# A change to a kernel

A Trainium2 kernel in raw Bass. Each change is traced through the code before it is run; then its result is given, and at the end why.

## The inputs

From the reference program:

~~~python
kernel_name = 'mk_adj_seq_d1_adj_r2_d04b78'
~~~

The reference program's inputs, by name, type and shape:

~~~text
x: float32 [2048, 256]
adj: int32 [2048, 2048]
L0_gnn_Wq: float32 [256, 256]
L0_gnn_bq: float32 [256]
L0_gnn_Wk: float32 [256, 256]
L0_gnn_bk: float32 [256]
L0_gnn_Wv: float32 [256, 256]
L0_gnn_bv: float32 [256]
L0_gnn_Wo: float32 [256, 256]
L0_gnn_bo: float32 [256]
L0_gnn_W1: float32 [1024, 256]
L0_gnn_b1: float32 [1024]
L0_gnn_W2: float32 [256, 1024]
L0_gnn_b2: float32 [256]
L0_gnn_ln1_g: float32 [256]
L0_gnn_ln1_b: float32 [256]
L0_gnn_ln2_g: float32 [256]
L0_gnn_ln2_b: float32 [256]
~~~

## The kernel

This version passes the check below. Parts that the changes do not touch are left out, as marked.

~~~python
from contextlib import ExitStack
import concourse.bass as bass
from concourse import mybir
F32 = mybir.dt.float32
F16 = mybir.dt.float16
BF16 = mybir.dt.bfloat16
I32 = mybir.dt.int32
ALU = mybir.AluOpType
ACT = mybir.ActivationFunctionType
AX = mybir.AxisListType
P = 128
N = 2048
D = 256
H = 8
DK = D // H
FF = 1024
T = N // P
KD = D // P
FB = FF // P
SLOTS = 8
LIST = 16
QUARTER = N // 4
SELF = SLOTS
VIRT = SLOTS + 1
ALLS = SLOTS + 2
SCALE = 1.0 / float(DK) ** 0.5
EPS = 1e-5
MASKED = -1e30
VCOLS = D + 2 * H + 1
BIAS = 5 * D
ADJ_RING = 4
CODE_RING = 4
LAG = 5
OUT_LAG = 6
def build(nc, x, x_t, adj, w_kvq, bias_row, w_o, w_1, b_1, w_2, ln_rows, ln1_columns, out):
    kv_table = nc.dram_tensor("kv_table", (N, 2 * D), F32).ap()
    with ExitStack() as ctx:
        def sb(name, shape, dt=F32):
            return ctx.enter_context(nc.sbuf_tensor(name, shape, dt))
        def sem(name):
            return ctx.enter_context(nc.semaphore(name))
# ... lines 42 to 49 left out
        ones = sb("ones", [P, P])
# ... lines 51 to 53 left out
        before = sb("before", [P, P])
# ... lines 55 to 57 left out
        kv = sb("kv", [P, T, 2 * D])
# ... lines 59 to 61 left out
        count = sb("count", [P, T])
        xt = sb("xt", [P, ADJ_RING, KD, P])
        adj_ring = sb("adj_ring", [P, ADJ_RING, N], I32)
# ... lines 65 to 67 left out
        gath = sb("gath", [P, 2, SLOTS, 2 * D])
        idx_ring = sb("idx_ring", [P, 2, SLOTS], I32)
# ... lines 70 to 84 left out
        small = sb("small", [P, 8, T])
# ... lines 86 to 98 left out
        coded = pv[:].rearrange("p u s d -> p (u s d)")[:, 0:CODE_RING * N // 2].bitcast(F16).rearrange("p (r n) -> p r n", n=N)
        onehot16 = adj_ring[:, 0, 0:N // 2].bitcast(F16).rearrange("p (t n) -> p t n", t=T)
        onehot = adj_ring[:, 1].bitcast(F32).rearrange("p (t n) -> p t n", t=T)
# ... lines 102 to 117 left out
        psum = ctx.enter_context(nc.psum_tensor("psum", [P, 8, 512], F32))
        bank = [psum[:, b] for b in range(8)]
# ... lines 120 to 125 left out
        gathered = [sem(f"gathered{i}") for i in range(2)]
# ... lines 127 to 131 left out
        kv_product = sem("kv_product")
        q_product = sem("q_product")
        kv_stored = sem("kv_stored")
        q_stored = sem("q_stored")
        table_written = sem("table_written")
        diag_cleared = sem("diag_cleared")
        mask_cast = sem("mask_cast")
        coded_ready = sem("coded_ready")
        cands_ready = sem("cands_ready")
# ... lines 141 to 151 left out
        onehot16_ready = sem("onehot16_ready")
        onehot_ready = sem("onehot_ready")
        listed_count = sem("listed_count")
        misses_ready = sem("misses_ready")
        misses_summed = sem("misses_summed")
        flag_ready = sem("flag_ready")
        idx_staged = sem("idx_staged")
        vlist_product = sem("vlist_product")
        vq_product = sem("vq_product")
        vidx_ready = sem("vidx_ready")
        v_step = sem("v_step")
# ... lines 163 to 212 left out
        def wait(eng, s, value):
            if not isinstance(value, int) or value > 0:
                eng.wait_ge(s, value)
        def wait_alone(eng, s, value):
            eng.wait_ge(s, value)
            eng.sem_inc(passed, 1)
        def steps(eng, step):
            for t in range(0, OUT_LAG):
                step(t, t % 2)
            with eng.Fori(OUT_LAG // 2, T // 2) as g:
                t = g * 2
                step(t, 0)
                step(t + 1, 1)
            for t in range(T, T + OUT_LAG):
                step(t, t % 2)
        def on(t, lag):
            return not isinstance(t, int) or 0 <= t - lag < T
        def both_ways(eng, fast, dense):
            eng.wait_ge(flag_ready, 1)
            flag = eng.value_load(flag_i[0:1, 0:1], min_val=0, max_val=1)
            with eng.If(flag < 1):
                fast()
            with eng.Else():
                dense()
        @block.sync
        def _(sp):
            sp.dma_start(wkvq[:], w_kvq.rearrange("(k p) n -> p k n", p=P)).then_inc(weights_in, 16)
            sp.wait_ge(bias_zeroed, 1)
            for r in range(3):
                sp.dma_start(b_raw[32 * r:32 * r + 1, :], bias_row).then_inc(biases_in, 16)
            for r in range(ADJ_RING):
                sp.dma_start(adj_ring[:, r], adj[bass.ts(r, P), :]).then_inc(adj_in[r], 16)
                sp.dma_start(xt[:, r], x_t[r].rearrange("p (k n) -> p k n", k=KD)).then_inc(xt_in[r], 16)
            with sp.Fori(1, T // ADJ_RING) as g:
                i = g * ADJ_RING
                for r in range(ADJ_RING):
                    sp.wait_ge(mask_cast, i + (r + 1 - ADJ_RING))
                    sp.dma_start(adj_ring[:, r], adj[bass.ds((i + r) * P, P), :]).then_inc(adj_in[r], 16)
                    sp.wait_ge(q_product, i + (r + 1 - ADJ_RING))
                    sp.dma_start(xt[:, r], x_t[bass.ds(i + r, 1)].rearrange("t p (k n) -> p (t k) n", k=KD)).then_inc(xt_in[r], 16)
            sp.dma_start(wo[:], w_o.rearrange("(k p) n -> p k n", p=P)).then_inc(late_weights_in, 16)
            sp.dma_start(w1[:], w_1.rearrange("(k p) n -> p k n", p=P)).then_inc(late_weights_in, 16)
            sp.dma_start(w2[:], w_2.rearrange("(k p) n -> p k n", p=P)).then_inc(late_weights_in, 16)
            sp.dma_start(b1[:], b_1).then_inc(late_weights_in, 16)
            sp.dma_start(ln1_cols[:], ln1_columns).then_inc(late_weights_in, 16)
            for r in range(4):
                sp.dma_start(ln[:, r], ln_rows[r:r + 1, :].to_broadcast([P, D])).then_inc(late_weights_in, 16)
            def step(t, u, dense):
                if on(t, 0):
                    wait(sp, r1_ready, t - 1)
                    sp.dma_start(xr[:, u], x[bass.ds(t * P, P), :]).then_inc(xr_in[u], 16)
                    if dense:
                        if isinstance(t, int) and t == 0:
                            sp.wait_ge(vlist_product, 1)
                        wait(sp, d_mask_step, 2 * t)
                        sp.dma_start(adj_ring[:, 0], adj[bass.ds(t * P, P), :]).then_inc(dense_adj_in, 16)
                if on(t, OUT_LAG):
                    sp.wait_ge(out_ready, t - (OUT_LAG - 1))
                    sp.dma_start(out[bass.ds((t - OUT_LAG) * P, P), :], outs[:, u]).then_inc(stored[u], 16)
            both_ways(sp, lambda: steps(sp, lambda t, u: step(t, u, False)),
                      lambda: steps(sp, lambda t, u: step(t, u, True)))
            for u in range(2):
                sp.wait_ge(stored[u], 16 * T // 2)
        @block.gpsimd
        def _(pool):
            nc.gpsimd.memset(b_raw, 0.0).then_inc(bias_zeroed, 1)
            nc.gpsimd.memset(not_eye_i[:], 1).then_inc(pool_consts, 1)
            nc.gpsimd.memset(ones[:], 1.0).then_inc(pool_consts, 1)
            nc.gpsimd.memset(ones_bf[:], 1.0).then_inc(pool_consts, 1)
            nc.gpsimd.memset(eye[:], 0.0).then_inc(pool_consts, 1)
            nc.gpsimd.memset(minus_half[:], -0.5).then_inc(pool_consts, 1)
            nc.gpsimd.memset(table_end[:], float(N)).then_inc(pool_consts, 1)
            nc.gpsimd.iota(lists[:, :, LIST], [[-P, T]], base=N, channel_multiplier=-1,
                           allow_small_or_imprecise_dtypes=True).then_inc(pool_consts, 1)
            pool.wait_ge(pool_consts, 7)
            nc.gpsimd.affine_select(out=not_eye_i[:], in_=not_eye_i[:], compare_op=ALU.not_equal, fill=0.0,
                                    base=0, pattern=[[-1, P]], channel_multiplier=1).then_inc(pool_consts, 1)
            nc.gpsimd.iota(col_no[:], [[-1, N]], base=N, channel_multiplier=0,
                           allow_small_or_imprecise_dtypes=True).then_inc(pool_consts, 1)
            nc.gpsimd.affine_select(out=not_eye[:], in_=ones[:], compare_op=ALU.not_equal, fill=0.0,
                                    base=0, pattern=[[-1, P]], channel_multiplier=1).then_inc(pool_consts, 1)
            nc.gpsimd.affine_select(out=eye[:], in_=eye[:], compare_op=ALU.not_equal, fill=1.0,
                                    base=0, pattern=[[-1, P]], channel_multiplier=1).then_inc(pool_consts, 1)
            nc.gpsimd.affine_select(out=before[:], in_=ones[:], compare_op=ALU.is_gt, fill=0.0,
                                    base=0, pattern=[[1, P]], channel_multiplier=-1).then_inc(pool_consts, 1)
            pool.wait_ge(pool_consts, 12)
            def clear_diagonal(i, r):
                pool.wait_ge(adj_in[r], i * (16 // ADJ_RING) + 16)
                blk = adj_ring[:, r, bass.ds((i + r) * P, P)]
                nc.gpsimd.tensor_tensor(blk, blk, not_eye_i[:], ALU.mult).then_inc(diag_cleared, 1)
            for r in range(ADJ_RING):
                clear_diagonal(0, r)
            pool.wait_ge(bias_step, 6)
            nc.gpsimd.memset(gath[:].rearrange("p u s d -> p (u s d)"), 0.0).then_inc(gath_zeroed, 1)
            with pool.Fori(1, T // ADJ_RING) as g:
                for r in range(ADJ_RING):
                    clear_diagonal(g * ADJ_RING, r)
            for h in range(2):
                pool.wait_ge(mask_cast, T - 1 + h)
                nc.gpsimd.memset(adj_ring[:, 2 + h].bitcast(F32), 0.0).then_inc(gath_v_zeroed, 1)
            pool.wait_ge(table_written, 16 * T)
            pool.wait_ge(gath_zeroed, 1)
            def rows_of(ix, dst, done, slots=range(SLOTS)):
                for s in slots:
                    pool.indirect_dma_start(dst[:, s, :], None, kv_table,
                                            bass.IndirectOffsetOnAxis(ap=ix[:, s:s + 1], axis=0),
                                            bounds_check=N - 1, oob_is_err=False).then_inc(done, 16)
            def gather(t, u):
                wait_alone(pool, idx_staged, t + 1)
                if not isinstance(t, int) or t > 1:
                    wait_alone(pool, pv_ready, t - 1)
                rows_of(idx_ring[:, u], gath[:, u], gathered[u])
            def rstd(t, u, mv, res, mv_sem, var_sem, res_sem):
                wait_alone(pool, mv_sem, t + 1)
                nc.gpsimd.tensor_scalar(res[:, u, 0:1], mv[:, u, 1:2], EPS, None, ALU.add).then_inc(var_sem, 1)
                pool.wait_ge(var_sem, t + 1)
                nc.gpsimd.tensor_tensor(res[:, u, 1:2], res[:, u, 0:1], minus_half[:], ALU.pow).then_inc(res_sem, 1)
            def keep(t, u):
                row = h1keep[:, t % 4] if isinstance(t, int) else h1keep[:, bass.ds(t % 4, 1)].rearrange("p a n -> p (a n)")
                if not isinstance(t, int) or t > 3:
                    wait_alone(pool, r2_ready, t - 3)
                wait_alone(pool, normed, t + 1)
                nc.gpsimd.tensor_tensor(row, xn[:, u], ln[:, 0], ALU.mult).then_inc(h1_scaled, 1)
                wait_alone(pool, h1_scaled, t + 1)
                nc.gpsimd.tensor_tensor(row, row, ln[:, 1], ALU.add).then_inc(h1_kept, 1)
            def step(t, u, dense):
                if not dense and (not isinstance(t, int) or 1 <= t < T - 1):
                    gather(t + 1, 1 - u)
                if on(t, 2):
                    keep(t - 2, u)
                if on(t, 1):
                    rstd(t - 1, 1 - u, mv1, rstd1, mv1_ready, var1_ready, rstd1_ready)
                if on(t, LAG):
                    rstd(t - LAG, 1 - u, mv2, rstd2, mv2_ready, var2_ready, rstd2_ready)
            gather(0, 0)
            wait_alone(pool, idx_staged, 2)
            rows_of(idx_ring[:, 1], gath[:, 1], gathered[1], range(SLOTS // 2))
            pool.wait_ge(gath_v_zeroed, 2)
            pool.wait_ge(vidx_ready, 1)
            rows_of(vidx[:], gath_v, v_gathered)
            rows_of(idx_ring[:, 1], gath[:, 1], gathered[1], range(SLOTS // 2, SLOTS))
            def fast():
                for t in range(0, OUT_LAG):
                    step(t, t % 2, False)
                with pool.Fori(OUT_LAG // 2, (T - 2) // 2) as g:
                    t = g * 2
                    step(t, 0, False)
                    step(t + 1, 1, False)
                for t in range(T - 2, T + OUT_LAG):
                    step(t, t % 2, False)
            both_ways(pool, fast, lambda: steps(pool, lambda t, u: step(t, u, True)))
        @block.tensor
        def _(pe):
            mm, tr = nc.tensor.matmul, nc.tensor.transpose
            def bias(dst, first, at):
                mm(dst, ones_bf[0:96, :], bias_parts[:, at:at + dst.shape[-1]], start=first, stop=False)
            pe.wait_ge(weights_in, 16)
            pe.wait_ge(pool_consts, 12)
            pe.wait_ge(bias_step, 6)
            with pe.Fori(0, T // ADJ_RING) as g:
                i = g * ADJ_RING
                for r in range(ADJ_RING):
                    b = r % 2
                    pe.wait_ge(xt_in[r], i * (16 // ADJ_RING) + 16)
                    pe.wait_ge(kv_stored, i + (r + 1))
                    bias(bank[b], True, 0)
                    for k in range(KD):
                        last = mm(bank[b], xt[:, r, k], wkvq[:, k, 0:2 * D], start=False, stop=k == KD - 1)
                    last.then_inc(kv_product, 1)
                    pe.wait_ge(q_stored, i + (r + 1))
                    bias(bank[2 + b][:, 0:D], True, 2 * D)
                    for k in range(KD):
                        last = mm(bank[2 + b][:, 0:D], xt[:, r, k], wkvq[:, k, 2 * D:3 * D], start=False, stop=k == KD - 1)
                    last.then_inc(q_product, 1)
            pe.wait_ge(overflow_marked, 1)
            mm(bank[7][0:T, 0:P], small[:, 0], ones[:], start=True, stop=True).then_inc(totals_summed, 1)
            mm(bank[6][:, 0:T], before[:], small[:, 0], start=True, stop=False)
            pe.wait_ge(totals_copied, 1)
            mm(bank[6][:, 0:T], vdata[0:T, 0:P], before[0:T, 0:T], start=False, stop=True).then_inc(places_summed, 1)
            pe.wait_ge(onehot16_ready, 1)
            for t in range(T):
                last = mm(bank[5][:, 0:SLOTS + 1], onehot16[:, t], lists[:, t, SLOTS:LIST + 1], start=t == 0, stop=t == T - 1)
            last.then_inc(vlist_product, 1)
            pe.wait_ge(misses_ready, 2)
            mm(bank[4][0:1, 0:2], ones[:, 0:1], small[:, 4, 0:2], start=True, stop=True).then_inc(misses_summed, 1)
            def post(t, u, first=None):
                if on(t, 1):
                    pe.wait_ge(pv_ready, t)
                    if first and on(t, 0):
                        first(t, u)
                    wait(pe, ctx_copied, t - 1)
                    for k in range(KD):
                        for s in range(ALLS):
                            last = mm(bank[1][:, bass.ts(k, P)], pv[:, 1 - u, s, bass.ts(k, P)], eye[:],
                                      start=k == 0 and s == 0, stop=s == ALLS - 1, skip_group_check=True)
                    last.then_inc(ctx_summed, 1)
                if on(t, 1):
                    pe.wait_ge(ctx_copied, t)
                    wait(pe, r1_ready, t - 1)
                    bias(bank[2][:, 0:D], True, 3 * D)
                    for k in range(KD):
                        last = mm(bank[2][:, 0:D], ctx_t[:, k], wo[:, k], start=False, stop=k == KD - 1)
                    last.then_inc(wo_done, 1)
                if u == 1 and on(t, 3):
                    pe.wait_ge(h1_copied, t - 1)
                    for g in range(FB // 2):
                        wait(pe, relu_done, 2 * (t - 3) + g - 1)
                        for j in range(2):
                            for k in range(KD):
                                f = 2 * g + j
                                last = mm(bank[4 + g % 2][:, bass.ts(j, 2 * P)], w1[:, k, bass.ts(f, P)],
                                          h1_t[:, k].rearrange("p a b -> p (a b)"),
                                          start=k == 0 and j == 0, stop=k == KD - 1, skip_group_check=True)
                        last.then_inc(ff1_ready, 1)
                if u == 0 and on(t, 4):
                    pe.wait_ge(relu_done, 2 * (t - 4) + FB // 2)
                    for v in range(2):
                        wait(pe, r2_ready, t - 5 + v)
                        bias(bank[6 + v][:, 0:D], True, 4 * D)
                        for f in range(FB):
                            last = mm(bank[6 + v][:, 0:D], hid[:, f, v], w2[:, f], start=False, stop=f == FB - 1)
                        last.then_inc(ff2_done, 1)
                if on(t, 1):
                    pe.wait_ge(normed, t)
                    wait(pe, h1_copied, t - 1)
                    for k in range(KD):
                        last = tr(bank[3][:, bass.ts(k, P)], xn[:, 1 - u, bass.ts(k, P)], eye[:])
                    last.then_inc(h1_turned, 1)
            def fetch_virtual(t, u):
                pe.wait_ge(turned_ready, t + 1)
                wait(pe, pv_ready, t)
                mm(bank[0][:, 0:VCOLS], turned[:, u], vdata[:], start=True, stop=True).then_inc(merged, 1)
            def fast():
                pe.wait_ge(onehot_ready, 1)
                for t in range(T):
                    last = mm(bank[4][:, 0:D], onehot[:, t], q[:, t], start=t == 0, stop=t == T - 1)
                last.then_inc(vq_product, 1)
                pe.wait_ge(v_done, 1)
                fetch_virtual(0, 0)
                steps(pe, lambda t, u: post(t, u, fetch_virtual))
            def dense():
                def heads(t):
                    if not isinstance(t, int) or t > 1:
                        wait_alone(pe, ctx_copied, t - 1)
                    with pe.Fori(0, H) as h:
                        n = t * H + h
                        k0, m0 = n * 10, n * 14
                        pe.wait_ge(d_staged, k0 + 1)
                        tr(bank[1][0:DK, 0:P], d_q, eye[:]).then_inc(d_product, 1)
                        for c in range(4):
                            pe.wait_ge(d_staged, k0 + 2 + c)
                            for j in range(4):
                                last = tr(bank[1][0:DK, bass.ts(j, P)], d_k[:, 4 * c + j], eye[:])
                            last.then_inc(d_product, 1)
                            pe.wait_ge(d_staged, k0 + 3 + c)
                            mm(bank[0], d_qt, d_t[0:DK], start=True, stop=True).then_inc(d_product, 1)
                        pe.wait_ge(d_exp, n + 1)
                        for c in range(4):
                            if c:
                                pe.wait_ge(d_staged, k0 + 6 + c)
                            for j in range(4):
                                last = tr(bank[1][:, bass.ts(j, P)], d_p[:, bass.ts(4 * c + j, P)], eye[:])
                            last.then_inc(d_product, 1)
                            pe.wait_ge(d_staged, k0 + 7 + c)
                            for j in range(4):
                                m = 4 * c + j
                                last = mm(bank[0][:, 0:DK], d_t[:, bass.ts(j, P)],
                                          kv[:, m, bass.ds(h * DK + D, DK)], start=m == 0, stop=m == T - 1)
                        last.then_inc(d_product, 1)
                def step(t, u):
                    if on(t, 0):
                        heads(t)
                    post(t, u)
                steps(pe, step)
            pe.wait_ge(late_weights_in, 16 * 9)
            both_ways(pe, fast, dense)
        @block.scalar
        def _(act):
            af = nc.scalar.activation
            with act.Fori(0, T // ADJ_RING) as g:
                i = g * ADJ_RING
                for pair in range(0, ADJ_RING, 2):
                    for u in range(2):
                        t, r = i + (pair + u), pair + u
                        act.wait_ge(diag_cleared, t + 1)
                        act.wait_ge(cands_ready, t + 1)
                        af(coded[:, r], adj_ring[:, r], ACT.Sign, accum_out=count[:, bass.ds(t, 1)]).then_inc(mask_cast, 1)
                    for u in range(2):
                        t = i + (pair + u)
                        kv_rows = kv[:, bass.ds(t, 1)].rearrange("p a n -> p (a n)")
                        act.wait_ge(kv_product, t + 1)
                        af(kv_rows, bank[u], ACT.Copy).then_inc(kv_stored, 1)
                        act.wait_ge(q_product, t + 1)
                        af(q[:, bass.ds(t, 1)].rearrange("p a n -> p (a n)"), bank[2 + u][:, 0:D], ACT.Copy).then_inc(q_stored, 1)
                        act.wait_ge(kv_stored, t + 3)
                        act.dma_start(kv_table[bass.ds(t * P, P), :], kv_rows).then_inc(table_written, 16)
            def index(dst, codes, done):
                af(dst, codes, ACT.Identity, bias=table_end[:, 0:1], scale=-1.0).then_inc(done, 1)
            def stage_idx(t, u):
                wait(act, gathered[u], (t - u) * (SLOTS * 8))
                src = lists[:, t, 0:SLOTS] if isinstance(t, int) else lists[:, bass.ds(t, 1), 0:SLOTS].rearrange("p a s -> p (a s)")
                index(idx_ring[:, u], src, idx_staged)
            act.wait_ge(lists_done, 1)
            stage_idx(0, 0)
            stage_idx(1, 1)
            act.wait_ge(vlist_product, 1)
            index(vidx[:], bank[5][:, 0:SLOTS], vidx_ready)
            def ctx_copy(t, u):
                act.wait_ge(ctx_summed, t + 1)
                wait(act, wo_done, t)
                af(ctx_t[:].rearrange("p a b -> p (a b)"), bank[1][:, 0:D], ACT.Copy).then_inc(ctx_copied, 1)
            def relus(t):
                for g in range(FB // 2):
                    act.wait_ge(ff1_ready, 2 * (t - 3) + g + 1)
                    if g == 0:
                        wait(act, ff2_done, t - 3)
                    for j in range(2):
                        f = 2 * g + j
                        last = af(hid[:, f].rearrange("p a b -> p (a b)"), bank[4 + g % 2][:, bass.ts(j, 2 * P)],
                                  ACT.Relu, bias=b1[:, f:f + 1])
                    last.then_inc(relu_done, 1)
            def h1_copy(t, u):
                act.wait_ge(h1_turned, t + 1)
                wait(act, ff1_ready, 2 * (t - u))
                for k in range(KD):
                    last = af(h1_t[:, k, u], bank[3][:, bass.ts(k, P)], ACT.Identity,
                              bias=ln1_cols[:, KD + k:KD + k + 1], scale=ln1_cols[:, k:k + 1])
                last.then_inc(h1_copied, 1)
            def post(t, u):
                if u == 1 and on(t, 3):
                    relus(t)
                if on(t, 1):
                    h1_copy(t - 1, 1 - u)
            def fast():
                act.wait_ge(onehot16_ready, 1)
                af(onehot.rearrange("p t n -> p (t n)"), onehot16.rearrange("p t n -> p (t n)"), ACT.Copy).then_inc(onehot_ready, 1)
                act.wait_ge(v_shifted, 1)
                af(ex[:, 0:SLOTS].rearrange("p s h -> p (s h)"), sc[:, 1, 0:SLOTS].rearrange("p s h -> p (s h)"),
                   ACT.Exp, scale=SCALE).then_inc(v_exp, 1)
                def step(t, u):
                    if on(t, 1):
                        ctx_copy(t - 1, 1 - u)
                    if on(t, 0):
                        act.wait_ge(shifted, t + 1)
                        af(ex[:].rearrange("p s h -> p (s h)"), sc[:, u].rearrange("p s h -> p (s h)"),
                           ACT.Exp, scale=SCALE).then_inc(exp_done, 1)
                    if not isinstance(t, int) or t < T - 2:
                        stage_idx(t + 2, u)
                    post(t, u)
                for t in range(0, OUT_LAG):
                    step(t, t % 2)
                with act.Fori(OUT_LAG // 2, (T - 2) // 2) as g:
                    t = g * 2
                    step(t, 0)
                    step(t + 1, 1)
                for t in range(T - 2, T + OUT_LAG):
                    step(t, t % 2)
            def dense():
                def step(t, u):
                    if on(t, 0):
                        with act.Fori(0, H) as h:
                            act.wait_ge(d_max, t * H + h + 1)
                            af(d_p, d_sc, ACT.Exp, bias=mx[:, 0:1], scale=SCALE, accum_out=lsum[:, 0:1]).then_inc(d_exp, 1)
                    if on(t, 1):
                        ctx_copy(t - 1, 1 - u)
                    post(t, u)
                steps(act, step)
            act.wait_ge(late_weights_in, 16 * 9)
            both_ways(act, fast, dense)
        @block.vector
        def _(dve):
            v = nc.vector
            v.memset(small[:, 7, 1:2], 0.0).then_inc(kv_stored, 2)
            v.memset(small[:, 7, 2:3], 0.0).then_inc(q_stored, 2)
            v.memset(small[:, 7, 3:4], 0.0).then_inc(cands_ready, CODE_RING)
            dve.wait_ge(biases_in, 48)
            v.tensor_copy(b_hi, b_raw).then_inc(bias_step, 1)
# ... lines 590 to 596 left out
            v.tensor_tensor(bias_parts[64:96, :], b_rest[64:96], b_mid[64:96], ALU.subtract).then_inc(bias_step, 1)
            def first_8(i, pair, u):
                wait_alone(dve, cands_ready, i + (u + 1 + CODE_RING))
                v.max(top[:, u, 0:8], cand[:, pair + u]).then_inc(tops_ready, 1)
            def without_them(i, pair, u):
                wait_alone(dve, tops_ready, i + (u + 1))
                v.match_replace(cand_rest[:, u], top[:, u, 0:8], cand[:, pair + u], 0.0).then_inc(rest_ready, 1)
            def second_8(i, u):
                wait_alone(dve, rest_ready, i + (u + 1))
                v.max(top[:, u, 8:16], cand_rest[:, u]).then_inc(listed, 1)
            def keep_lists(i):
                dve.wait_ge(listed, i + 2)
                v.tensor_copy(lists[:, bass.ds(i, 2), 0:LIST], top[:]).then_inc(lists_done, 1)
            def code(i, pair, u):
                dve.wait_ge(mask_cast, i + (u + 1))
                v.tensor_tensor(coded[:, pair + u], coded[:, pair + u], col_no[:], ALU.mult).then_inc(coded_ready, 1)
            def candidates(pair, u, c):
                return v.max(cand[:, pair + u, bass.ts(c, 8)], coded[:, pair + u, bass.ts(c, QUARTER)])
            def scan(i, pair, others):
                code(i, pair, 0)
                code(i, pair, 1)
                wait_alone(dve, coded_ready, i + 1)
                for c in range(4):
                    last = candidates(pair, 0, c)
                    if c == 3:
                        last.then_inc(cands_ready, 1)
                    if others and c < 2:
                        first_8(i - 2, 2 - pair, c)
# ... lines 625 to 627 left out
                for c in range(4):
                    last = candidates(pair, 1, c)
                    if c == 3:
                        last.then_inc(cands_ready, 1)
                    if others and c < 2:
                        second_8(i - 2, c)
# ... lines 634 to 649 left out
            dve.wait_ge(lists_done, T // 2)
            v.tensor_scalar(small[:, 0], lists[:, :, SLOTS], 0.0, None, ALU.is_gt).then_inc(overflow_marked, 1)
            v.tensor_scalar(small[:, 6], lists[:, :, SLOTS], 0.0, -1.0, ALU.is_gt, ALU.mult).then_inc(overflow_marked, 1)
            present = prod[:, 0, 0:T * LIST].rearrange("p (t s) -> p t s", s=LIST)
            v.tensor_scalar(present, lists[:, :, 0:LIST], 0.0, None, ALU.is_gt).then_inc(listed_count, 1)
            dve.wait_ge(totals_summed, 1)
            v.tensor_copy(vdata[0:T, 0:P], bank[7][0:T, 0:P]).then_inc(totals_copied, 1)
            dve.wait_ge(listed_count, 1)
            v.tensor_reduce(small[:, 1], present, AX.X, ALU.add).then_inc(listed_count, 1)
            v.tensor_reduce(small[:, 4, 1:2], small[:, 0], AX.X, ALU.add).then_inc(misses_ready, 1)
            dve.wait_ge(places_summed, 1)
            dve.wait_ge(overflow_marked, 2)
            v.scalar_tensor_tensor(out=small[:, 3], in0=bank[6][:, 0:T], scalar=float(N), in1=small[:, 6],
                                   op0=ALU.subtract, op1=ALU.mult).then_inc(place_ready, 1)
            dve.wait_ge(place_ready, 1)
            v.tensor_tensor(onehot16, col_no[:, 0:P].unsqueeze(1).to_broadcast([P, T, P]),
                            small[:, 3].unsqueeze(2).to_broadcast([P, T, P]), ALU.is_equal).then_inc(onehot16_ready, 1)
            dve.wait_ge(listed_count, 2)
            v.tensor_tensor(small[:, 2], count[:], small[:, 1], ALU.not_equal).then_inc(listed_count, 1)
            dve.wait_ge(listed_count, 3)
            v.tensor_reduce(small[:, 4, 0:1], small[:, 2], AX.X, ALU.add).then_inc(misses_ready, 1)
            v.tensor_scalar(mask[:], lists[:, :, 0:SLOTS], 0.0, MASKED, ALU.is_equal, ALU.mult).then_inc(v_step, 1)
            dve.wait_ge(misses_summed, 1)
            v.tensor_scalar(small[0:1, 5, 0:1], bank[4][0:1, 0:1], 0.0, None, ALU.is_gt).then_inc(v_step, 1)
            v.tensor_scalar(small[0:1, 5, 1:2], bank[4][0:1, 1:2], float(P), None, ALU.is_gt).then_inc(v_step, 1)
            dve.wait_ge(v_step, 3)
            v.tensor_tensor(flag_i[:], small[0:1, 5, 0:1], small[0:1, 5, 1:2], ALU.max).then_inc(flag_ready, 1)
            def ln1_add(t, u):
                dve.wait_ge(wo_done, t + 1)
                dve.wait_ge(xr_in[u], (t - u) * 8 + 16)
                v.tensor_tensor(r1[:, u], bank[2][:, 0:D], xr[:, u], ALU.add).then_inc(r1_ready, 1)
            def ln1_stats(t, u):
                dve.wait_ge(r1_ready, t + 1)
                v.bn_stats(stats[:, 0], r1[:, u]).then_inc(stats1, 1)
            def ln1_mean(t, u):
                wait_alone(dve, stats1, t + 1)
                v.bn_aggr(mv1[:, u], stats[:, 0]).then_inc(mv1_ready, 1)
            def ln1_norm(t, u):
                dve.wait_ge(rstd1_ready, t + 1)
                wait(dve, h1_turned, t - 1)
                wait(dve, h1_scaled, t - 1)
                v.tensor_scalar(xn[:, u], r1[:, u], mv1[:, u, 0:1], rstd1[:, u, 1:2], ALU.subtract, ALU.mult).then_inc(normed, 1)
            def ln2_add(t, u):
                row = h1keep[:, t % 4] if isinstance(t, int) else h1keep[:, bass.ds(t % 4, 1)].rearrange("p a n -> p (a n)")
                dve.wait_ge(ff2_done, t + 1)
                dve.wait_ge(h1_kept, t + 1)
                v.tensor_tensor(r2[:, u], bank[6 + u][:, 0:D], row, ALU.add).then_inc(r2_ready, 1)
            def ln2_stats(t, u):
                dve.wait_ge(r2_ready, t + 1)
                v.bn_stats(stats[:, 1], r2[:, u]).then_inc(stats2, 1)
            def ln2_mean(t, u):
                wait_alone(dve, stats2, t + 1)
                v.bn_aggr(mv2[:, u], stats[:, 1]).then_inc(mv2_ready, 1)
            def ln2_half(t, u):
                dve.wait_ge(rstd2_ready, t + 1)
                wait(dve, out_ready, t)
                v.scalar_tensor_tensor(out=lntmp[:], in0=r2[:, u], scalar=mv2[:, u, 0:1], in1=ln[:, 2],
                                       op0=ALU.subtract, op1=ALU.mult).then_inc(half2, 1)
            def ln2_out(t, u):
                wait(dve, stored[u], (t - u) * 8)
                dve.wait_ge(half2, t + 1)
                v.scalar_tensor_tensor(out=outs[:, u], in0=lntmp[:], scalar=rstd2[:, u, 1:2], in1=ln[:, 3],
                                       op0=ALU.mult, op1=ALU.add).then_inc(out_ready, 1)
            def turn(t, u):
                wait(dve, merged, t - 1)
                src = col_no[:, bass.ts(t, P)] if isinstance(t, int) else col_no[:, bass.ds(t * P, P)]
                v.tensor_scalar(turned[:, u], src, vlist[:, SLOTS:SLOTS + 1], None, ALU.is_equal).then_inc(turned_ready, 1)
            def tile_of(a, t, *rest):
                if isinstance(t, int):
                    return a[(slice(None), t) + rest]
                return a[(slice(None), bass.ds(t, 1)) + rest].rearrange("p a n -> p (a n)")
            def products(t, u):
                dve.wait_ge(gathered[u], (t - u) * (SLOTS * 8) + 16 * SLOTS)
                qt = tile_of(q, t)
                v.tensor_tensor(prod[:, SELF], qt, tile_of(kv, t, slice(0, D)), ALU.mult)
                v.tensor_tensor(prod[:, 0:SLOTS], gath[:, u, :, 0:D], qt.unsqueeze(1).to_broadcast([P, SLOTS, D]), ALU.mult).then_inc(prods_ready, 1)
            def scores(t, u):
                dve.wait_ge(prods_ready, t + 1)
                v.tensor_reduce(sc[:, u, 0:SLOTS + 1].rearrange("p s h -> p (s h)"),
                                prod[:].rearrange("p s (h d) -> p (s h) d", d=DK), AX.X, ALU.add).then_inc(scores_ready, 1)
            def virtual_absent(t, u):
                dve.wait_ge(merged, t + 1)
                v.tensor_scalar(absent[:], bank[0][:, VCOLS - 1:VCOLS], -MASKED, MASKED, ALU.mult, ALU.add).then_inc(absent_ready, 1)
            def virtual_max(t, u):
                dve.wait_ge(absent_ready, t + 1)
                v.tensor_scalar(sc[:, u, VIRT], bank[0][:, D:D + H], absent[:, 0:1], None, ALU.add).then_inc(masked_scores, 1)
            def mask_scores(t, u):
                dve.wait_ge(scores_ready, t + 1)
                v.tensor_tensor(sc[:, u, 0:SLOTS], sc[:, u, 0:SLOTS],
                                tile_of(mask, t).unsqueeze(2).to_broadcast([P, SLOTS, H]), ALU.add).then_inc(masked_scores, 1)
            def maximum(t, u):
                dve.wait_ge(masked_scores, t * 2 + 2)
                v.tensor_reduce(mx[:], sc[:, u].rearrange("p s h -> p h s"), AX.X, ALU.max).then_inc(max_ready, 1)
            def shift(t, u):
                dve.wait_ge(max_ready, t + 1)
                v.tensor_tensor(sc[:, u], sc[:, u], mx[:].unsqueeze(1).to_broadcast([P, ALLS, H]), ALU.subtract).then_inc(shifted, 1)
            def virtual_sum(t, u):
                dve.wait_ge(exp_done, t + 1)
                v.tensor_tensor(ex[:, VIRT], ex[:, VIRT], bank[0][:, D + H:D + 2 * H], ALU.mult).then_inc(virtual_scaled, 1)
            def sums(t, u):
                dve.wait_ge(virtual_scaled, t + 1)
                v.tensor_reduce(lsum[:], ex[:].rearrange("p s h -> p h s"), AX.X, ALU.add).then_inc(sums_ready, 1)
            def inverse(t, u):
                dve.wait_ge(sums_ready, t + 1)
                v.reciprocal(rinv[:], lsum[:]).then_inc(inverse_ready, 1)
            def weights(t, u):
                dve.wait_ge(inverse_ready, t + 1)
                v.tensor_tensor(wts[:], ex[:], rinv[:].unsqueeze(1).to_broadcast([P, ALLS, H]), ALU.mult).then_inc(weights_ready, 1)
# ... lines 758 to 767 left out
            def step(t, u):
                w = 1 - u
                now, ln1, ln2, ln2_end = on(t, 0), on(t, 1), on(t, LAG), on(t, OUT_LAG)
                if not isinstance(t, int) or t < T - 1:
                    turn(t + 1, w)
                if not isinstance(t, int) or 0 < t < T:
                    products(t, u)
                    scores(t, u)
                if now:
                    virtual_absent(t, u)
                    mask_scores(t, u)
                if ln2:
                    ln2_add(t - LAG, w)
                if now:
                    virtual_max(t, u)
                if ln2:
                    ln2_stats(t - LAG, w)
                if now:
                    maximum(t, u)
                if ln2:
                    ln2_mean(t - LAG, w)
                if ln2_end:
                    ln2_half(t - OUT_LAG, u)
                if now:
                    shift(t, u)
                if ln2_end:
                    ln2_out(t - OUT_LAG, u)
                if now:
                    virtual_sum(t, u)
                if ln1:
                    ln1_add(t - 1, w)
                if now:
                    sums(t, u)
                if ln1:
                    ln1_stats(t - 1, w)
                if now:
                    inverse(t, u)
                if ln1:
                    ln1_mean(t - 1, w)
                if now:
                    weights(t, u)
                    weigh(t, u)
                if ln1:
                    ln1_norm(t - 1, w)
            def fast():
                dve.wait_ge(vidx_ready, 1)
                v.tensor_copy(vlist[:], bank[5][:, 0:SLOTS + 1]).then_inc(v_step, 1)
                dve.wait_ge(v_step, 4)
                v.tensor_scalar(vmask[:], vlist[:, 0:SLOTS], 0.0, MASKED, ALU.is_equal, ALU.mult).then_inc(v_step, 1)
                turn(0, 0)
                dve.wait_ge(vq_product, 1)
                v.tensor_copy(vq[:], bank[4][:, 0:D]).then_inc(v_step, 1)
                products(0, 0)
                scores(0, 0)
                vsc = sc[:, 1, 0:SLOTS]
                dve.wait_ge(v_gathered, 16 * SLOTS)
                dve.wait_ge(v_step, 6)
                dve.wait_ge(scores_ready, 1)
                v.tensor_tensor(prod[:, 0:SLOTS], gath_v[:, :, 0:D], vq[:].unsqueeze(1).to_broadcast([P, SLOTS, D]), ALU.mult).then_inc(v_step, 1)
                dve.wait_ge(v_step, 7)
                v.tensor_reduce(vsc.rearrange("p s h -> p (s h)"),
                                prod[:, 0:SLOTS].rearrange("p s (h d) -> p (s h) d", d=DK), AX.X, ALU.add).then_inc(v_step, 1)
                dve.wait_ge(v_step, 8)
                v.tensor_tensor(vsc, vsc, vmask[:].unsqueeze(2).to_broadcast([P, SLOTS, H]), ALU.add).then_inc(v_step, 1)
                dve.wait_ge(v_step, 9)
                v.tensor_reduce(vdata[:, D:D + H], vsc.rearrange("p s h -> p h s"), AX.X, ALU.max).then_inc(v_step, 1)
                dve.wait_ge(v_step, 10)
                v.tensor_tensor(vsc, vsc, vdata[:, D:D + H].unsqueeze(1).to_broadcast([P, SLOTS, H]), ALU.subtract).then_inc(v_shifted, 1)
                v.memset(vdata[:, VCOLS - 1:VCOLS], 1.0).then_inc(v_step, 1)
                dve.wait_ge(v_exp, 1)
                v.tensor_reduce(vdata[:, D + H:D + 2 * H], ex[:, 0:SLOTS].rearrange("p s h -> p h s"), AX.X, ALU.add).then_inc(v_step, 1)
                dve.wait_ge(v_step, 12)
                v.reciprocal(rinv[:], vdata[:, D + H:D + 2 * H]).then_inc(v_step, 1)
                dve.wait_ge(v_step, 13)
                v.tensor_tensor(wts[:, 0:SLOTS], ex[:, 0:SLOTS], rinv[:].unsqueeze(1).to_broadcast([P, SLOTS, H]), ALU.mult).then_inc(v_step, 1)
                dve.wait_ge(v_step, 14)
                v.tensor_tensor(pv[:, 0, 0:SLOTS].rearrange("p s (h d) -> p s h d", d=DK),
                                gath_v[:, :, D:2 * D].rearrange("p s (h d) -> p s h d", d=DK),
                                wts[:, 0:SLOTS].unsqueeze(3).to_broadcast([P, SLOTS, H, DK]), ALU.mult).then_inc(v_step, 1)
                dve.wait_ge(v_step, 15)
                v.tensor_reduce(vdata[:, 0:D], pv[:, 0, 0:SLOTS].rearrange("p s d -> p d s"), AX.X, ALU.add).then_inc(v_done, 1)
                for t in range(0, OUT_LAG):
                    step(t, t % 2)
                with dve.Fori(OUT_LAG // 2, (T - 2) // 2) as g:
                    t = g * 2
                    step(t, 0)
                    step(t + 1, 1)
                for t in range(T - 2, T + OUT_LAG):
                    step(t, t % 2)
            def dense():
                dve.wait_ge(v_gathered, 16 * SLOTS)
                v.memset(pv[:].rearrange("p u s d -> p (u s d)"), 0.0).then_inc(v_step, 1)
                dve.wait_ge(v_step, 4)
                def attend(t, u):
                    dve.wait_ge(dense_adj_in, t * 16 + 16)
                    v.tensor_scalar(d_mask, adj_ring[:, 0], 0.0, MASKED, ALU.is_equal, ALU.mult).then_inc(d_mask_step, 1)
                    dve.wait_ge(d_mask_step, t * 2 + 1)
                    blk = d_mask[:, bass.ds(t * P, P)]
                    v.tensor_tensor(blk, blk, not_eye[:], ALU.mult).then_inc(d_mask_step, 1)
                    wait_alone(dve, d_mask_step, t * 2 + 2)
                    if not isinstance(t, int) or t > 1:
                        wait_alone(dve, ctx_summed, t - 1)
                    with dve.Fori(0, H) as h:
                        n = t * H + h
                        k0, m0 = n * 10, n * 14
                        v.tensor_copy(d_k, kv[:, :, bass.ds(h * DK, DK)])
                        qh = q[:, bass.ds(t, 1), bass.ds(h * DK, DK)].rearrange("p a n -> p (a n)")
                        v.tensor_copy(d_q, qh).then_inc(d_staged, 1)
                        dve.wait_ge(d_product, m0 + 1)
                        v.tensor_copy(d_qt, bank[1][0:DK, 0:P]).then_inc(d_staged, 1)
                        for c in range(4):
                            dve.wait_ge(d_product, m0 + 2 + 2 * c)
                            v.tensor_copy(d_t[0:DK], bank[1][0:DK]).then_inc(d_staged, 1)
                            dve.wait_ge(d_product, m0 + 3 + 2 * c)
                            last = v.tensor_tensor(d_sc[:, bass.ts(c, 512)], bank[0], d_mask[:, bass.ts(c, 512)], ALU.add)
                        last.then_inc(d_inv, 1)
                        dve.wait_ge(d_inv, n * 3 + 1)
                        v.tensor_reduce(rinv[:, 0:1], d_sc, AX.X, ALU.max).then_inc(d_inv, 1)
                        dve.wait_ge(d_inv, n * 3 + 2)
                        v.tensor_scalar(mx[:, 0:1], rinv[:, 0:1], -SCALE, None, ALU.mult).then_inc(d_max, 1)
                        dve.wait_ge(d_exp, n + 1)
                        v.reciprocal(rinv[:, 1:2], lsum[:, 0:1]).then_inc(d_inv, 1)
                        for c in range(4):
                            dve.wait_ge(d_product, m0 + 10 + c)
                            v.tensor_copy(d_t, bank[1]).then_inc(d_staged, 1)
                        dve.wait_ge(d_product, m0 + 14)
                        dve.wait_ge(d_inv, n * 3 + 3)
                        v.tensor_scalar(pv[:, u, 0, bass.ds(h * DK, DK)], bank[0][:, 0:DK], rinv[:, 1:2], None, ALU.mult).then_inc(d_done, 1)
                    dve.wait_ge(d_done, t * H + H)
                    v.memset(absent[:], 0.0).then_inc(pv_ready, 1)
                def step(t, u):
                    if on(t, 0):
                        attend(t, u)
                    if on(t, 1):
                        ln1_add(t - 1, 1 - u)
                        ln1_stats(t - 1, 1 - u)
                        ln1_mean(t - 1, 1 - u)
                    if on(t, LAG):
                        ln2_add(t - LAG, 1 - u)
                        ln2_stats(t - LAG, 1 - u)
                        ln2_mean(t - LAG, 1 - u)
                    if on(t, OUT_LAG):
                        ln2_half(t - OUT_LAG, u)
                        ln2_out(t - OUT_LAG, u)
                    if on(t, 1):
                        ln1_norm(t - 1, 1 - u)
                steps(dve, step)
            dve.wait_ge(late_weights_in, 16 * 9)
            dve.wait_ge(q_stored, T + 2)
            dve.wait_ge(kv_stored, T + 2)
            both_ways(dve, fast, dense)
def kernel(**inputs):
# ... lines 920 to 940 left out
    for name, v in laid.items():
        v = np.ascontiguousarray(v)
        arrays[f"in_{name}_dram"] = v
        args.append(nc.dram_tensor(f"in_{name}_dram", v.shape, mb.dt.from_np(v.dtype), kind="ExternalInput").ap())
    out = nc.dram_tensor("out_0_dram", (2048, 256), mb.dt.float32, kind="ExternalOutput").ap()
# ... lines 946 to 949 left out
~~~

## The check

Each version is built for the chip and then run in the instruction-level simulator with its race detector on. The run must end, and the outputs must be finite and agree with the reference within bounds. A version can fail by a data race, a semaphore race, a deadlock, NaN or inf, wrong values, a read of memory that it has not written, or a refusal by the build. The simulator fills memory that was never written with NaN and refuses most reads of bytes that still belong to an earlier tile. The race detector takes semaphore waits and drains, with what follows from them, as order. Queue order serves between TensorE's matmuls and transposes, except in the row-tile case below; on another engine it does not order a compute instruction's write after an earlier compute instruction's read, whatever the distance. It also counts as data races, when nothing orders them, two engines on one PSUM bank and 32-partition quadrant, reads included; two matmuls from different row tiles of one tiling mode into one bank and quadrant; and two Pool instructions in which different Q7 cores both read or both write the same 16 partitions, the cores being counted from each operand's start partition. A wait on an engine's compute instruction covers its earlier compute instructions. Most reads of SBUF or PSUM bytes last written under another tensor's name are refused, padding included.

## Change 1, to the kernel above

~~~diff
--- before.py
+++ after.py
@@ -264,6 +264,7 @@
                     if dense:
                         if isinstance(t, int) and t == 0:
                             sp.wait_ge(vlist_product, 1)
+                            sp.wait_ge(onehot_ready, 1)
                         wait(sp, d_mask_step, 2 * t)
                         sp.dma_start(adj_ring[:, 0], adj[bass.ds(t * P, P), :]).then_inc(dense_adj_in, 16)
                 if on(t, OUT_LAG):
@@ -312,8 +313,8 @@
                 nc.gpsimd.memset(adj_ring[:, 2 + h].bitcast(F32), 0.0).then_inc(gath_v_zeroed, 1)
             pool.wait_ge(table_written, 16 * T)
             pool.wait_ge(gath_zeroed, 1)
-            def rows_of(ix, dst, done, slots=range(SLOTS)):
-                for s in slots:
+            def rows_of(ix, dst, done):
+                for s in range(SLOTS):
                     pool.indirect_dma_start(dst[:, s, :], None, kv_table,
                                             bass.IndirectOffsetOnAxis(ap=ix[:, s:s + 1], axis=0),
                                             bounds_check=N - 1, oob_is_err=False).then_inc(done, 16)
@@ -345,12 +346,10 @@
                 if on(t, LAG):
                     rstd(t - LAG, 1 - u, mv2, rstd2, mv2_ready, var2_ready, rstd2_ready)
             gather(0, 0)
-            wait_alone(pool, idx_staged, 2)
-            rows_of(idx_ring[:, 1], gath[:, 1], gathered[1], range(SLOTS // 2))
             pool.wait_ge(gath_v_zeroed, 2)
             pool.wait_ge(vidx_ready, 1)
             rows_of(vidx[:], gath_v, v_gathered)
-            rows_of(idx_ring[:, 1], gath[:, 1], gathered[1], range(SLOTS // 2, SLOTS))
+            gather(1, 1)
             def fast():
                 for t in range(0, OUT_LAG):
                     step(t, t % 2, False)
@@ -393,8 +392,13 @@
             for t in range(T):
                 last = mm(bank[5][:, 0:SLOTS + 1], onehot16[:, t], lists[:, t, SLOTS:LIST + 1], start=t == 0, stop=t == T - 1)
             last.then_inc(vlist_product, 1)
+            pe.wait_ge(q_stored, T + 2)
             pe.wait_ge(misses_ready, 2)
-            mm(bank[4][0:1, 0:2], ones[:, 0:1], small[:, 4, 0:2], start=True, stop=True).then_inc(misses_summed, 1)
+            mm(bank[3][0:1, 0:2], ones[:, 0:1], small[:, 4, 0:2], start=True, stop=True).then_inc(misses_summed, 1)
+            pe.wait_ge(onehot_ready, 1)
+            for t in range(T):
+                last = mm(bank[4][:, 0:D], onehot[:, t], q[:, t], start=t == 0, stop=t == T - 1)
+            last.then_inc(vq_product, 1)
             def post(t, u, first=None):
                 if on(t, 1):
                     pe.wait_ge(pv_ready, t)
@@ -443,10 +447,6 @@
                 wait(pe, pv_ready, t)
                 mm(bank[0][:, 0:VCOLS], turned[:, u], vdata[:], start=True, stop=True).then_inc(merged, 1)
             def fast():
-                pe.wait_ge(onehot_ready, 1)
-                for t in range(T):
-                    last = mm(bank[4][:, 0:D], onehot[:, t], q[:, t], start=t == 0, stop=t == T - 1)
-                last.then_inc(vq_product, 1)
                 pe.wait_ge(v_done, 1)
                 fetch_virtual(0, 0)
                 steps(pe, lambda t, u: post(t, u, fetch_virtual))
@@ -489,23 +489,31 @@
         @block.scalar
         def _(act):
             af = nc.scalar.activation
-            with act.Fori(0, T // ADJ_RING) as g:
+            def casts(i, pair):
+                for u in range(2):
+                    act.wait_ge(diag_cleared, i + (u + 1))
+                    act.wait_ge(cands_ready, i + (u + 1))
+                    af(coded[:, pair + u], adj_ring[:, pair + u], ACT.Sign,
+                       accum_out=count[:, bass.ds(i + u, 1)]).then_inc(mask_cast, 1)
+            def projected(i):
+                for u in range(2):
+                    kv_rows = kv[:, bass.ds(i + u, 1)].rearrange("p a n -> p (a n)")
+                    act.wait_ge(kv_product, i + (u + 1))
+                    af(kv_rows, bank[u], ACT.Copy).then_inc(kv_stored, 1)
+                    act.wait_ge(q_product, i + (u + 1))
+                    af(q[:, bass.ds(i + u, 1)].rearrange("p a n -> p (a n)"), bank[2 + u][:, 0:D], ACT.Copy).then_inc(q_stored, 1)
+                    act.wait_ge(kv_stored, i + (u + 3))
+                    act.dma_start(kv_table[bass.ds((i + u) * P, P), :], kv_rows).then_inc(table_written, 16)
+            casts(0, 0)
+            with act.Fori(0, T // ADJ_RING - 1) as g:
                 i = g * ADJ_RING
-                for pair in range(0, ADJ_RING, 2):
-                    for u in range(2):
-                        t, r = i + (pair + u), pair + u
-                        act.wait_ge(diag_cleared, t + 1)
-                        act.wait_ge(cands_ready, t + 1)
-                        af(coded[:, r], adj_ring[:, r], ACT.Sign, accum_out=count[:, bass.ds(t, 1)]).then_inc(mask_cast, 1)
-                    for u in range(2):
-                        t = i + (pair + u)
-                        kv_rows = kv[:, bass.ds(t, 1)].rearrange("p a n -> p (a n)")
-                        act.wait_ge(kv_product, t + 1)
-                        af(kv_rows, bank[u], ACT.Copy).then_inc(kv_stored, 1)
-                        act.wait_ge(q_product, t + 1)
-                        af(q[:, bass.ds(t, 1)].rearrange("p a n -> p (a n)"), bank[2 + u][:, 0:D], ACT.Copy).then_inc(q_stored, 1)
-                        act.wait_ge(kv_stored, t + 3)
-                        act.dma_start(kv_table[bass.ds(t * P, P), :], kv_rows).then_inc(table_written, 16)
+                casts(i + 2, 2)
+                projected(i)
+                casts(i + 4, 0)
+                projected(i + 2)
+            casts(T - 2, 2)
+            projected(T - 4)
+            projected(T - 2)
             def index(dst, codes, done):
                 af(dst, codes, ACT.Identity, bias=table_end[:, 0:1], scale=-1.0).then_inc(done, 1)
             def stage_idx(t, u):
@@ -517,6 +525,7 @@
             stage_idx(1, 1)
             act.wait_ge(vlist_product, 1)
             index(vidx[:], bank[5][:, 0:SLOTS], vidx_ready)
+            af(onehot.rearrange("p t n -> p (t n)"), onehot16.rearrange("p t n -> p (t n)"), ACT.Copy).then_inc(onehot_ready, 1)
             def ctx_copy(t, u):
                 act.wait_ge(ctx_summed, t + 1)
                 wait(act, wo_done, t)
@@ -544,8 +553,6 @@
                 if on(t, 1):
                     h1_copy(t - 1, 1 - u)
             def fast():
-                act.wait_ge(onehot16_ready, 1)
-                af(onehot.rearrange("p t n -> p (t n)"), onehot16.rearrange("p t n -> p (t n)"), ACT.Copy).then_inc(onehot_ready, 1)
                 act.wait_ge(v_shifted, 1)
                 af(ex[:, 0:SLOTS].rearrange("p s h -> p (s h)"), sc[:, 1, 0:SLOTS].rearrange("p s h -> p (s h)"),
                    ACT.Exp, scale=SCALE).then_inc(v_exp, 1)
@@ -670,8 +677,8 @@
             v.tensor_reduce(small[:, 4, 0:1], small[:, 2], AX.X, ALU.add).then_inc(misses_ready, 1)
             v.tensor_scalar(mask[:], lists[:, :, 0:SLOTS], 0.0, MASKED, ALU.is_equal, ALU.mult).then_inc(v_step, 1)
             dve.wait_ge(misses_summed, 1)
-            v.tensor_scalar(small[0:1, 5, 0:1], bank[4][0:1, 0:1], 0.0, None, ALU.is_gt).then_inc(v_step, 1)
-            v.tensor_scalar(small[0:1, 5, 1:2], bank[4][0:1, 1:2], float(P), None, ALU.is_gt).then_inc(v_step, 1)
+            v.tensor_scalar(small[0:1, 5, 0:1], bank[3][0:1, 0:1], 0.0, None, ALU.is_gt).then_inc(v_step, 1)
+            v.tensor_scalar(small[0:1, 5, 1:2], bank[3][0:1, 1:2], float(P), None, ALU.is_gt).then_inc(v_step, 1)
             dve.wait_ge(v_step, 3)
             v.tensor_tensor(flag_i[:], small[0:1, 5, 0:1], small[0:1, 5, 1:2], ALU.max).then_inc(flag_ready, 1)
             def ln1_add(t, u):
@@ -815,10 +822,10 @@
                 dve.wait_ge(v_step, 4)
                 v.tensor_scalar(vmask[:], vlist[:, 0:SLOTS], 0.0, MASKED, ALU.is_equal, ALU.mult).then_inc(v_step, 1)
                 turn(0, 0)
+                products(0, 0)
+                scores(0, 0)
                 dve.wait_ge(vq_product, 1)
                 v.tensor_copy(vq[:], bank[4][:, 0:D]).then_inc(v_step, 1)
-                products(0, 0)
-                scores(0, 0)
                 vsc = sc[:, 1, 0:SLOTS]
                 dve.wait_ge(v_gathered, 16 * SLOTS)
                 dve.wait_ge(v_step, 6)
@@ -856,6 +863,7 @@
                     step(t, t % 2)
             def dense():
                 dve.wait_ge(v_gathered, 16 * SLOTS)
+                dve.wait_ge(vq_product, 1)
                 v.memset(pv[:].rearrange("p u s d -> p (u s d)"), 0.0).then_inc(v_step, 1)
                 dve.wait_ge(v_step, 4)
                 def attend(t, u):
~~~

### Trace

1. Hunks in order.
 - SP dense: adds `sp.wait_ge(onehot_ready, 1)` before the `adj_ring[:, 0]` load.
 - Pool: `rows_of` loses its slot range; the split gather into `gath[:, 1]` becomes `gather(1, 1)`, after the `gath_v` gather.
 - PE: new wait `q_stored, T + 2`; the misses product moves from bank 4 to bank 3; the 16 `onehot` matmuls into bank 4 move ahead of the branch.
 - ACT: the projection loop becomes `casts` and `projected`, with casts one pair ahead; the `onehot` copy moves behind the `vidx` index, ahead of the branch.
 - DVE: flag reads move to bank 3; `products(0, 0)` and `scores(0, 0)` go ahead of the `vq` copy; dense waits `vq_product`.

2. ACT trip count. `casts(0, 0)` does tiles 0 and 1. `Fori(0, 3)` gives i = 0, 4, 8. With i = 0: casts 2,3, projected 0,1, casts 4,5, projected 2,3. With i = 8: casts 10,11, projected 8,9, casts 12,13, projected 10,11. The tail does casts 14,15, projected 12,13, projected 14,15. Each tile occurs once in ascending order, so `mask_cast` ends at 16 and `kv_stored` and `q_stored` at 18. Ring slots: tile 4 uses slot 0 and tile 14 uses slot 2, both t mod 4. Banks `u` and `2 + u` equal t mod 2, as on PE.

3. Can the earlier cast overwrite a coded slot in use? Tile t waits `cands_ready >= t + 1`. DVE starts that semaphore at 4, so tile 4 needs 5, meaning the four maxima of tile 0 are done; the increment is on the c = 3 maximum and covers the earlier ones. Tile 15 needs 16, which is tile 11, the last user of slot 3. The slot is free when it is written.

4. Does running casts ahead close a cycle? Tiles 0 to 3 are loaded without waits on `mask_cast` or `q_product`. Casts 4,5 need SP to load tile 5, which follows the `xt` load of tile 4, waiting `q_product >= 1`. PE tile 0 needs only the starting 2 of `kv_stored` and `q_stored`, and `projected(0)` precedes casts 4,5 anyway. Middle trip, i = 4: casts 6,7 need the `adj` load of tile 7, behind the `xt` load of tile 6, with `q_product >= 3`. PE tile 2 needs `kv_stored >= 3`, given by projected tile 0. Last: casts 14,15 need `q_product >= 11`; PE tile 10 needs `kv_stored >= 11`, tile 8, projected in trip i = 8. DVE `code` for tiles i, i+1 waits `mask_cast`, given before. Part of `scan` is left out; the printed part adds no wait on a projection. No cycle appears.

5. Does `projected` keep its order? The copy waits `kv_product`, then `kv_stored, i + (u + 3)` precedes the `kv_table` store: 3 for tile 0, 18 for tile 15. The waits of the removed loop are all present. Pool still waits `table_written, 16 * T`.

6. Bank 3 for the misses. PE wrote q of odd tiles there; ACT read tile 15's copy last. `pe.wait_ge(q_stored, T + 2)` is 18 = 2 + 16, so that read is over, and 18 cannot be reached earlier. DVE reads bank 3 after `misses_summed`. While it reads, PE writes bank 4, a different bank. The next PE write of bank 3 is `tr` in `post`, after PE waited `flag_ready`, whose producer waits `v_step, 3`, which covers both flag reads.

7. Bank 4 for `vq`. The misses product has left it and the projections use only banks 0 to 3. DVE copies it after `vq_product`. The first ff1 matmul into bank 4 in fast follows `v_done`, later on DVE than the copy, chained by the `v_step` waits. In dense nobody reads it and PE order holds between PE writes. Bank 5, read by ACT for `vidx`, is settled for PE by `onehot_ready`, a later ACT instruction; the DVE `vlist` read is before `v_done`.

8. Who writes `onehot` before the early product? The ACT copy, into `adj_ring[:, 1]`, under the same tensor. Its wait `onehot16_ready` is gone, but ACT has just waited `vlist_product`, raised by PE after `pe.wait_ge(onehot16_ready, 1)`, so `onehot16` is written. The earlier ACT read of that slot, the cast of tile 13, needs more than queue order: DVE `code` waited `mask_cast` for every tile, `lists_done` reaches T // 2 after it, then `onehot16_ready`, then `vlist_product`. That chain orders it. Pool memsets touch slots 2 and 3 only. The copy reads 2048 fp16 values and writes 2048 fp32, filling one 8 KiB slot. `q` is complete by the step 6 wait.

9. Can the prologue deadlock? ACT reaches the copy needing only `lists_done` and `vlist_product`; PE raises the latter before it waits for misses or `onehot_ready`. `misses_ready` comes from DVE without any wait on `vq_product`. DVE then waits `misses_summed`, which PE issues before the `onehot_ready` wait. Everything advances.

10. Pool. `gather(0, 0)` waits `idx_staged >= 1`. The `gath_v` gather then waits `gath_v_zeroed` 2 and `vidx_ready`. `gather(1, 1)` waits `idx_staged >= 2`, and t = 1 skips the `pv_ready` wait, right for a first use of slot 1. It adds 8 × 16 = 128 to `gathered[1]`; `products(1, 1)` waits 0 + 128 and `stage_idx(3, 1)` waits 2 × 64 = 128. In fast, `step` continues with t = 1, so `gather(2, 0)`: no tile is fetched twice.

11. DVE reorder. `products(0, 0)` waits `gathered[0] >= 128`, issued before Pool's wait for `vidx_ready`. It needs q and kv tile 0, covered by the `q_stored` and `kv_stored` waits before the branch. `present` lived in `prod`; its reduce is covered by the `listed_count, 2` wait. The later `prod[:, 0:SLOTS]` write still follows `scores_ready, 1`. `v_step` counts: mask and flags 3, `vlist` 4, `vmask` 5, `vq` 6, which the `v_step, 6` wait needs. Whether `prod` shares bytes elsewhere is in left-out lines.

12. Dense branch. SP's reload of slot 0 is held by `onehot_ready`, covering ACT's new read of `onehot16`, and by `vlist_product` for PE's. Slot 1 is read by the `vq` matmuls in both branches; DVE's dense writes start after `vq_product`, and ACT's `d_p` follows `d_max`. The aliases of the d_ buffers are left out. The `gath[:, 1]` gather was not waited for by dense before either, though half of its slots were issued earlier; this concerns dense only.

13. No fault is found. The riskiest new access is ACT's early write of `adj_ring[:, 1]` with its read of `onehot16`; `act.wait_ge(vlist_product, 1)` closes it. Next is the misses product in bank 3, closed by `pe.wait_ge(q_stored, T + 2)`. The forecast is a pass, with the unseen aliases as the remaining doubt.

Verdict before the run: it passes the check (chance of passing: 87 in 100).

### Result

The version passed the check.

## Why change 1 passed

A near version failed with a data race:

~~~text
PsumBankConflict: PSUM bank conflict (core 0): PE WRITE(psum) and the earlier Activation READ(psum) both use PSUM bank 3, partitions 0-31, and nothing orders them: the earlier instruction is Activation instruction #63 and engine PE is only synchronized with Activation instructions through #57.
Prior Instruction I-3963 : ACT Activation wait:S[q_product]>=16 out=[dt.float32@q_set+3840:[[4096, 128], [1, 256]]] in=[dt.float32@psum_set+1536:[[4096, 128], [1, 256]], 0, 1, 0] func=ActivationFunctionType.Copy  update:S[q_stored]++1
[cut]
~~~

From that version to this one:

~~~diff
--- before.py
+++ after.py
@@ -265,4 +265,5 @@
                         if isinstance(t, int) and t == 0:
                             sp.wait_ge(vlist_product, 1)
+                            sp.wait_ge(onehot_ready, 1)
                         wait(sp, d_mask_step, 2 * t)
                         sp.dma_start(adj_ring[:, 0], adj[bass.ds(t * P, P), :]).then_inc(dense_adj_in, 16)
@@ -392,4 +393,5 @@
                 last = mm(bank[5][:, 0:SLOTS + 1], onehot16[:, t], lists[:, t, SLOTS:LIST + 1], start=t == 0, stop=t == T - 1)
             last.then_inc(vlist_product, 1)
+            pe.wait_ge(q_stored, T + 2)
             pe.wait_ge(misses_ready, 2)
             mm(bank[3][0:1, 0:2], ones[:, 0:1], small[:, 4, 0:2], start=True, stop=True).then_inc(misses_summed, 1)
@@ -862,4 +864,5 @@
             def dense():
                 dve.wait_ge(v_gathered, 16 * SLOTS)
+                dve.wait_ge(vq_product, 1)
                 v.memset(pv[:].rearrange("p u s d -> p (u s d)"), 0.0).then_inc(v_step, 1)
                 dve.wait_ge(v_step, 4)
~~~

The change moves the misses product to `bank[3][0:1, 0:2]`, which PE also uses for the q of odd tiles. ACT copies that q out with `af(q[...], bank[2 + u][:, 0:D], ACT.Copy)`. The line that keeps this right is `pe.wait_ge(q_stored, T + 2)`. DVE starts `q_stored` at 2, so 18 means that all 16 copies are done.

The near version lacks that line, and its message names the pair: a PE write, and an Activation copy waiting `q_product >= 16`, with output offset 3840 = 15 × 256, so tile 15. PE was synchronized only through Activation instruction #57, and the read is #63. That fits PE's own wait for tile 15, `q_stored >= 16`, which reaches tile 13's copy; the mapping of #57 is likely, not stated. `misses_ready` does not help: no printed DVE wait before it covers the q copy of tile 15, since the last casts now precede `projected(T - 4)` and `projected(T - 2)`.

In the kernel before the change the misses product sat in bank 4, which no projection copy reads. The deciding rule is the check's: two engines on one bank and 32-partition quadrant need an order. The Trainium skill's PSUM page gives the same guard, by bank × quadrant.

On a chip. No chip run of this version is shown, and a pass in the simulator leaves that open.

The trace in hindsight. The forecast was right. Step 6 decided it: bank 3, tile 15's copy as the last reader, and 18 = 2 + 16 as the value that cannot be reached earlier. The near version's message names that same pair. Step 13 ranked this second, behind the `onehot` copy, for which no failing run is shown.



Steps 4, 11 and 12 left doubts on omitted lines: the rest of `scan`, and aliases of `prod` and the d_ buffers. The pass settles the prologue's progress in the simulator. Which branch ran is not shown, so step 12's dense order stays open.

To carry over. When a product moves to another PSUM bank, find that bank's last access by each other engine and check that the new writer is ordered behind it, as by a wait on its final increment or on a later one that covers it, start value included. The writer's earlier waits may stop a tile or two short.
